# A change to a kernel

A Trainium2 kernel in raw Bass for eight cores. Each change is traced through the code before it is run; then its result is given, and at the end why.

## The inputs

From the reference program:

~~~python
kernel_name = 'mk_recurrent_d1_jaxref_2048_1ffdc4'
~~~

The reference program's inputs, by name, type and shape, before any split over the cores:

~~~text
L0_attn_x: float32 [8, 2048, 2048]
L0_attn_Wqkv: float32 [2048, 6144]
L0_attn_bqkv: float32 [6144]
L0_attn_Wo: float32 [2048, 2048]
L0_attn_bo: float32 [2048]
L0_ffn_router_weight: float32 [16, 2048]
L0_ffn_e_bias: float32 [16]
L0_ffn_w_up: float32 [16, 2048, 1024]
L0_ffn_w_down: float32 [16, 1024, 2048]
L0_ffn_shared_up: float32 [2048, 4096]
L0_ffn_shared_down: float32 [4096, 2048]
~~~

## The kernel

This version passes the check below. Parts that the changes do not touch are left out, as marked.

~~~python
import math
from contextlib import ExitStack
import numpy as np
import concourse.bass as bass
import concourse.mybir as mybir
from concourse.bass_utils import run_bass_kernel_spmd
F32 = mybir.dt.float32
BF16 = mybir.dt.bfloat16
I32 = mybir.dt.int32
AF = mybir.ActivationFunctionType
ALU = mybir.AluOpType
AX = mybir.AxisListType
S = 2048
DM = 2048
NH, HS = 16, 128
NE = 16
IM = 1024
NT = 16
NX = 4
RSQ = 1.0 / math.sqrt(HS)
NSLOT = 47
RANK_AT = 37
ONEHOT_AT = 87
class K:
    pass
def declare(nc, ctx):
    k = K()
    k.nc = nc
    def din(name, shape):
        return nc.dram_tensor(name, shape, F32, kind="ExternalInput").ap()
# ... lines 31 to 35 left out
    k.rw_d = din("rw", [NE, DM])
# ... lines 37 to 41 left out
    k.out_d = nc.dram_tensor("out", [S, DM], F32, kind="ExternalOutput").ap()
    k.xn_d = nc.dram_tensor("xn_scr", [S, DM], BF16, kind="Internal").ap()
    k.y_d = nc.dram_tensor("y_scr", [NSLOT * 128, DM], F32, kind="Internal").ap()
    k.o_d = nc.dram_tensor("o_scr", [NH * HS, S], BF16, kind="Internal").ap()
    k.g_d = nc.dram_tensor("g_scr", [S, DM], BF16, kind="Internal").ap()
    def sb(name, shape, dt):
        return ctx.enter_context(nc.sbuf_tensor(name, shape, dt)).ap()
    k.xnT = sb("xn_sb", [128, NT, DM], BF16)
    k.big = sb("big_sb", [128, NT, DM], BF16)
    wk = sb("wk_sb", [128, 36864], BF16)
    k.idf = sb("ident_f", [128, 128], F32)
    k.idb = sb("ident_b", [128, 128], BF16)
    k.mask = sb("mask_add", [128, 128], BF16)
    k.ob2 = sb("o_stage", [128, 2, 256], BF16)
    k.rwT = sb("rwT", [128, NT, NE], F32)
    k.bq_cols = sb("bq_cols", [128, 48], F32)
    k.bq_sc = sb("bq_sc", [128, NH], F32)
    k.ebias = sb("ebias_bc", [128, NE], F32)
    k.utri = sb("utri", [128, 128], BF16)
    k.ones = sb("ones", [128, 128], BF16)
    k.pos_i = sb("pos_i", [128, 2, NT], I32)
    k.w12 = sb("w12", [128, 2, NT], F32)
    k.logits = sb("logits", [128, NT, NE], F32)
    k.r = sb("relu", [128, 512], F32)
    k.st = sb("stats", [128, 32], F32)
    def ps(name, shape, dt):
        return ctx.enter_context(nc.psum_tensor(name, shape, dt)).ap()
    k.psA = ps("psA", [128, 512], F32)
    k.psB = ps("psB", [128, 512], F32)
    k.psAB = [k.psA, k.psB]
    k.psC = ps("psC", [128, 2048], F32)
    k.psD = ps("psD", [128, 1024], BF16)
    psE = ps("psE", [128, 512], F32)
    k.psE = psE
    k.psO = [psE[:, 0:256], psE[:, 256:512]]
    def view(off, shape, dt):
        n = math.prod(shape[1:]) * (2 if dt == BF16 else 4)
        a = wk[:, off // 2:(off + n) // 2]
        if dt != BF16:
            a = a.bitcast(dt)
        if len(shape) == 3:
            a = a.rearrange("p (a b) -> p a b", b=shape[2])
        if len(shape) == 4:
            a = a.rearrange("p (a b c) -> p a b c", b=shape[2], c=shape[3])
        return a
    k.xb = [view(0, [128, DM], F32), view(8192, [128, DM], F32)]
    k.xn = [view(16384, [128, DM], F32), view(24576, [128, DM], F32)]
    k.dump = [view(32768, [128, DM], F32), view(43008, [128, DM], F32)]
    k.xt32 = [view(40960, [128, 256], F32), view(41984, [128, 256], F32)]
    k.cstage = view(68736, [128, 128], F32)[0:16]
    k.bstage = view(69248, [128, 128], F32)[0:48]
    k.rst = view(69760, [128, 2, 128], F32)[0:16]
    k.q = view(0, [128, S], BF16)
    k.kk = view(4096, [128, S], BF16)
    k.v = view(8192, [128, NT, HS], BF16)
    k.expS = view(12288, [128, S], F32)
    k.A = view(20480, [128, S], BF16)
    k.at = view(24576, [128, NT, 256], BF16)
    k.slab = [view(56448 + c * 4096, [128, NT, 128], BF16) for c in range(3)]
    k.y = view(32768, [128, DM], F32)
    k.xg = [view(40960, [128, DM], BF16), view(45056, [128, DM], BF16)]
    k.a = view(49152, [128, IM], BF16)
    k.idx = view(51200, [128, NSLOT, 8], I32)
    k.tok = view(52736, [128, NSLOT], I32)
    k.aT = view(54272, [128, 8, 128], BF16)
    k.xgT = view(68736, [128, NT, 128], BF16)
    bigf = k.big.rearrange("p a b -> p (a b)")
    k.wU = bigf[:, 0:16384].rearrange("p (a b) -> p a b", b=DM)
    k.wD = bigf[:, 16384:32768].rearrange("p (a b) -> p a b", b=DM)
    rt = bigf.bitcast(F32)
    def table(i, n=256):
        return rt[:, i * 256:i * 256 + n]
    k.T = [table(i) for i in range(24)]
    k.ohA = [rt[:, 6144 + c * 2048:8192 + c * 2048].rearrange("p (t q) -> p t q", q=128) for c in range(2)]
    k.ohB = [rt[:, 10240 + c * 1024:10240 + c * 1024 + NT * NSLOT].rearrange("p (t s) -> p t s", s=NSLOT) for c in range(2)]
    k.cmp = rt[:, 12288:12288 + NSLOT * NE].rearrange("p (s e) -> p s e", e=NE)
    k.iop = rt[:, 13312:13440]
    k.tokid = rt[:, 13440:13456]
    k.iu = rt[:, 13456:13472]
    k.ios = rt[:, 13472:13472 + NSLOT]
    k.gidxm = rt[:, 13520:13524]
    k.eidxm = rt[:, 13524:13540]
    k.k128 = rt[:, 13540:13556]
    k.es = rt[:, 13568:13568 + NSLOT]
    k.sk = rt[:, 13616:13616 + NSLOT]
    k.base = rt[:, 13664:13664 + NSLOT]
# ... lines 128 to 141 left out
    def sem(name):
        return ctx.enter_context(nc.semaphore(name))
    k.s_const = sem("s_const")
    k.d_ebias, k.d_bq = sem("d_ebias"), sem("d_bq")
    k.d_rst = [sem("d_rst0"), sem("d_rst1")]
    k.s_bqT, k.s_bqc, k.s_rwTp, k.s_rwT = sem("s_bqT"), sem("s_bqc"), sem("s_rwTp"), sem("s_rwT")
    k.d_x = [sem("d_x0"), sem("d_x1")]
    k.s_ln, k.s_sq, k.s_lnv, k.s_rs, k.s_xn = sem("s_ln"), sem("s_sq"), sem("s_lnv"), sem("s_rs"), sem("s_xn")
    k.s_tx, k.s_xnT, k.s_xt32, k.s_rt = sem("s_tx"), sem("s_xnT"), sem("s_xt32"), sem("s_rt")
    k.s_cst, k.s_lgT, k.s_lg = sem("s_cst"), sem("s_lgT"), sem("s_lg")
    k.s_sig, k.s_r, k.s_rank, k.s_tok, k.s_tab = sem("s_sig"), sem("s_r"), sem("s_rank"), sem("s_tok"), sem("s_tab")
    k.d_xnd = [sem("d_xnd0"), sem("d_xnd1")]
    k.d_xg, k.d_y = [sem("d_xg0"), sem("d_xg1")], [sem("d_y0"), sem("d_y1")]
# ... lines 155 to 170 left out
def groups(i):
    return [(r0, min(8, i + 1 - r0)) for r0 in range(0, i + 1, 8)]
def places(n):
    for c in range(12):
        if c % 2 == 1:
            yield c
    for i in range(NT + 1):
        yield 12 + 2 * i
        if i >= 4:
            yield 13 + 2 * i
def place_parts():
    table, p = {}, 0
    for n in range(NH):
        for w in places(n):
            if (n, w) >= (0, 12 + 2 * 8) and p < NSLOT * 11:
                table[n, w] = (p // 11, p % 11)
                p += 1
    assert p == NSLOT * 11, p
    return table
PARTS = place_parts()
# ... lines 191 to 207 left out
T_NO = count_transposes()
def last_group(n, i):
    return T_NO["p", n, i, len(groups(i)) - 1]
def up_source(k, e, ic):
    return k.shup_d[:, e * IM + ic * 128:e * IM + (ic + 1) * 128]
def down_source(k, e, half):
    return k.shdn_d[e * IM + half * 512:e * IM + half * 512 + 512, :]
def prog_pool(k, g):
# ... lines 216 to 224 left out
    def iota(out, pattern, base, mult):
        g.iota(out, pattern=pattern, base=base, channel_multiplier=mult,
               allow_small_or_imprecise_dtypes=True).then_inc(k.s_const, 1)
# ... lines 228 to 243 left out
    for c in range(3):
        for h in range(2):
            src = k.wqkv_d[:, ((c + 2) % 3) * DM:((c + 2) % 3) * DM + 128].rearrange("(ht p) c2 -> p ht c2", p=128)
            g.dma_start(k.slab[c][:, h * 8:h * 8 + 8, :], src[:, h * 8:h * 8 + 8, :]).then_inc(k.d_sl[c], 16)
    for tt in range(NT):
        g.wait_ge(k.s_xn, tt + 1)
        g.dma_start(k.xn_d[tt * 128:(tt + 1) * 128, :], k.xn[tt % 2]).then_inc(k.d_xnd[tt % 2], 16)
    def load_slab(n, c):
        if n > 0:
            g.wait_ge(k.s_qk, (n - 1) * 12 + 4 * (c + 1))
            g.wait_ge(k.d_sl[c], 32 * n)
        col = ((c + 2) % 3) * DM + n * 128
        src = k.wqkv_d[:, col:col + 128].rearrange("(ht p) c2 -> p ht c2", p=128)
        for h in range(2):
            g.dma_start(k.slab[c][:, h * 8:h * 8 + 8, :], src[:, h * 8:h * 8 + 8, :]).then_inc(k.d_sl[c], 16)
    def gather_rows(s):
        if s >= 2:
            g.wait_ge(k.s_tf, T_NO["x", s - 2, 1] + 1)
            g.wait_ge(k.d_xg[s % 2], 16 * (s // 2))
        g.indirect_dma_start(out=k.xg[s % 2], out_offset=None, in_=k.xn_d,
                             in_offset=bass.IndirectOffsetOnAxis(ap=k.tok[:, s:s + 1], axis=0),
                             bounds_check=r_tok, oob_is_err=False).then_inc(k.d_xg[s % 2], 16)
    up_rows = k.wup_d.rearrange("e (h two) c -> (e h) (two c)", two=2)
    dn_rows = k.wdn_d.rearrange("e i h -> (e i) h")
    def gather_up(s, h):
        if s > 0:
            g.wait_ge(k.s_u1, 4 * (s - 1) + 3 + h)
        for cc in range(4 * h, 4 * h + 4):
            g.indirect_dma_start(out=k.wU[:, cc, :], out_offset=None, in_=up_rows,
                                 in_offset=bass.IndirectOffsetOnAxis(ap=k.idx[:, s, cc:cc + 1], axis=0),
                                 bounds_check=r_w, oob_is_err=False).then_inc(k.d_wu[h], 16)
    def gather_down(s):
        if s > 0:
            g.wait_ge(k.s_d2, 4 * s)
        for ii in range(8):
            g.indirect_dma_start(out=k.wD[:, ii, :], out_offset=None, in_=dn_rows,
                                 in_offset=bass.IndirectOffsetOnAxis(ap=k.idx[:, s, ii:ii + 1], axis=0),
                                 bounds_check=r_w, oob_is_err=False).then_inc(k.d_wd, 16)
    def slot_loads(s, j):
        if j == 1 and s + 2 < NSLOT:
            gather_rows(s + 2)
        if s + 1 < NSLOT:
            if j == 4:
                gather_up(s + 1, 0)
            if j == 5:
                gather_up(s + 1, 1)
            if j == 10:
                gather_down(s + 1)
# ... lines 292 to 307 left out
    def load_up(G, ic):
        u = G * 8 + ic
        b = u % 2
        if u >= 2:
            g.wait_ge(k.s_up, 2 * (u - 2) + 2)
        src = up_source(k, G % NX, ic).rearrange("(ht p) c -> p ht c", p=128)
        for h in range(2):
            if u >= 2:
                g.wait_ge(k.d_up[b][h], 16 * (u // 2))
            g.dma_start(k.wup[b][:, h * 8:h * 8 + 8, :], src[:, h * 8:h * 8 + 8, :]).then_inc(k.d_up[b][h], 16)
# ... lines 318 to 324 left out
    for G in range(2 * NX):
        load_up(G, 0)
        load_up(G, 1)
        for h in range(2):
# ... lines 329 to 331 left out
            src = down_source(k, G % NX, h).rearrange("(ii p) h -> p ii h", p=128)
            g.dma_start(k.wdn[:, h * 4:h * 4 + 4, :], src).then_inc(k.d_dn[h], 16)
        if G % NX == 0:
            for i in range(G // NX * 16, G // NX * 16 + 16):
# ... lines 336 to 338 left out
                g.indirect_dma_start(out=k.rg, out_offset=None, in_=k.y_d,
                                     in_offset=bass.IndirectOffsetOnAxis(ap=k.pos_i[:, i % 2, i // 2:i // 2 + 1], axis=0),
                                     bounds_check=r_y, oob_is_err=False).then_inc(k.d_rg, 16)
                if i % 16 in (4, 8, 12):
                    load_up(G, 1 + i % 16 // 4)
# ... lines 344 to 347 left out
    for q4 in range(4):
        g.dma_start(k.xnT[:, q4 * 4:q4 * 4 + 4, :], wo[:, q4 * 4:q4 * 4 + 4, :]).then_inc(k.d_wo, 16)
    g.wait_ge(k.d_wo, 64)
def prog_sp(k, s):
    s.dma_start(k.ebias, k.ebias_d.rearrange("(o n) -> o n", o=1).partition_broadcast(128)).then_inc(k.d_ebias, 16)
    s.dma_start(k.bstage, k.bqkv_d.rearrange("(a b) -> a b", b=128)).then_inc(k.d_bq, 16)
    for ht in range(NT):
        if ht >= 2:
            s.wait_ge(k.s_rwTp, ht - 1)
        s.dma_start(k.rst[:, ht % 2, :], k.rw_d[:, ht * 128:(ht + 1) * 128]).then_inc(k.d_rst[ht % 2], 16)
    for tt in range(NT):
        if tt >= 2:
            s.wait_ge(k.s_xn, tt - 1)
        s.dma_start(k.xb[tt % 2], k.x_d[tt * 128:(tt + 1) * 128, :]).then_inc(k.d_x[tt % 2], 16)
    def store_y(slot, h):
        s.wait_ge(k.s_y, 4 * slot + 2 * h + 2)
        s.dma_start(k.y_d[slot * 128:(slot + 1) * 128, h * 1024:h * 1024 + 1024],
                    k.y[:, h * 1024:h * 1024 + 1024]).then_inc(k.d_y[h], 16)
    for n in range(NH):
        for w in range(12 + 2 * (NT + 1)):
            if (n, w) in PARTS and PARTS[n, w][1] in (8, 10):
                slot, j = PARTS[n, w]
                store_y(slot, (j - 8) // 2)
            if w > 16 and w % 4 == 1:
                p = (w - 17) // 4
                P = n * 8 + p
                s.wait_ge(k.s_O, P + 1)
                s.dma_start(k.o_d[n * HS:(n + 1) * HS, p * 256:p * 256 + 256],
                            k.ob2[:, P % 2, :]).then_inc(k.d_o[P % 2], 16)
    for H in range(2):
        for tt in range(8):
            gt = H * 8 + tt
            s.wait_ge(k.s_g, gt + 1)
            s.dma_start(k.g_d[gt * 128:(gt + 1) * 128, :], k.gst).then_inc(k.d_g, 16)
    s.wait_ge(k.d_g, 256)
    s.dma_start(k.big, k.o_d.rearrange("(n p) t -> p n t", p=HS)).then_inc(k.d_or, 16)
    s.wait_ge(k.s_acc, 2 * NX * 16)
    s.wait_ge(k.s_dn, 2 * NX * 16)
    s.dma_start(k.Bo, k.bo_d.rearrange("(o n) -> o n", o=1).partition_broadcast(128)).then_inc(k.d_Bo, 16)
    for tt in range(NT):
        j = tt % 2
        if tt >= 2:
            s.wait_ge(k.s_ob, 2 * (tt - 1))
            s.wait_ge(k.d_ox[j], 16 * (tt // 2))
            s.wait_ge(k.d_gl[j], 16 * (tt // 2))
            s.wait_ge(k.s_gf, tt - 1)
        s.dma_start(k.oxb[j], k.x_d[tt * 128:(tt + 1) * 128, :]).then_inc(k.d_ox[j], 16)
        s.dma_start(k.gld[j], k.g_d[tt * 128:(tt + 1) * 128, :]).then_inc(k.d_gl[j], 16)
        if tt >= 1:
            store_out(k, s, tt - 1)
    store_out(k, s, NT - 1)
    s.wait_ge(k.d_out[0], 16 * 8)
    s.wait_ge(k.d_out[1], 16 * 8)
def store_out(k, s, tt):
    s.wait_ge(k.s_ob, 2 * (tt + 1))
    s.dma_start(k.out_d[tt * 128:(tt + 1) * 128, :], k.ob[tt % 2]).then_inc(k.d_out[tt % 2], 16)
def prog_pe(k, t):
    t.wait_ge(k.s_const, 16)
    t.wait_ge(k.d_bq, 16)
    t.transpose(k.psA[:, 0:48], k.bstage, k.idf[0:48, 0:48]).then_inc(k.s_bqT, 1)
    for ht in range(NT):
        t.wait_ge(k.d_rst[ht % 2], 16 * (ht // 2 + 1))
        if ht > 0:
            t.wait_ge(k.s_rwT, ht)
        t.transpose(k.psB[:, 0:16], k.rst[:, ht % 2, :], k.idf[0:16, 0:16]).then_inc(k.s_rwTp, 1)
    t.wait_ge(k.s_bqc, 1)
    t.wait_ge(k.s_rwT, NT)
    for tp in range(8):
        t.wait_ge(k.s_xn, 2 * tp + 2)
        for ht in range(NT):
            i = tp * NT + ht
            pc = k.psC[:, (ht % 4) * 512:(ht % 4) * 512 + 512]
            if i >= 4:
                t.wait_ge(k.s_xt32, i - 3)
            t.transpose(pc[:, 0:128], k.xn[0][:, ht * 128:(ht + 1) * 128], k.idf)
            t.transpose(pc[:, 128:256], k.xn[1][:, ht * 128:(ht + 1) * 128], k.idf).then_inc(k.s_tx, 1)
            t.wait_ge(k.s_xt32, i + 1)
            if ht == 0 and tp > 0:
                t.wait_ge(k.s_cst, 2 * tp)
            t.matmul(k.psA[0:16, 0:256], k.rwT[:, ht, :], k.xt32[ht % 2],
                     start=(ht == 0), stop=(ht == NT - 1)).then_inc(k.s_rt, 1)
        for j in range(2):
            t.wait_ge(k.s_cst, 2 * tp + j + 1)
            if tp + j > 0:
                t.wait_ge(k.s_lg, 2 * tp + j)
            t.transpose(k.psB[:, 0:16], k.cstage, k.idf[0:16, 0:16]).then_inc(k.s_lgT, 1)
    def ranks():
        t.wait_ge(k.s_r, RANK_AT)
        t.wait_ge(k.s_lg, NT)
        t.wait_ge(k.s_cst, NT)
        t.matmul(k.psA[:, 0:256], k.utri, k.T[14].bitcast(BF16)[:, 0:256], start=True, stop=True)
        t.matmul(k.psB[:, 0:256], k.ones, k.T[14].bitcast(BF16)[:, 0:256], start=True, stop=True).then_inc(k.s_rank, 1)
    def token_table():
        t.wait_ge(k.s_r, ONEHOT_AT)
        for c in range(2):
            for tt in range(NT):
                mm = t.matmul(k.psE[:, 0:NSLOT], k.ohA[c][:, tt, :], k.ohB[c][:, tt, :],
                              start=(c + tt == 0), stop=(c == 1 and tt == NT - 1))
        mm.then_inc(k.s_tok, 1)
    def to_bank(no, blocks):
        if no > 0:
            t.wait_ge(k.s_tc, no)
        for b, block in enumerate(blocks):
            mm = t.transpose(k.psD[:, b * 128:b * 128 + 128], block, k.idb)
        mm.then_inc(k.s_tf, 1)
    def slot_part(s, j):
        if j < 2:
            t.wait_ge(k.d_xg[s % 2], 16 * (s // 2 + 1))
            rows = k.xg[s % 2].rearrange("p (cc q par) -> p cc par q", par=2, q=128)
            to_bank(T_NO["x", s, j], [rows[:, b // 2, b % 2, :] for b in range(8 * j, 8 * j + 8)])
        elif j < 6:
            c, h = (j - 2) // 2, j % 2
            if j == 2:
                t.wait_ge(k.s_tc, T_NO["x", s, 1] + 1)
                if s == 0:
                    t.wait_ge(k.s_tab, 1)
            if s > 0 and h == 0:
                t.wait_ge(k.s_y, 4 * s - 1 + c)
            t.wait_ge(k.d_wu[h], 64 * (s + 1))
            for b in range(8 * h, 8 * h + 8):
                mm = t.matmul(k.psAB[c], k.xgT[:, b, :],
                              k.wU[:, b // 2, b % 2 * 1024 + c * 512:b % 2 * 1024 + c * 512 + 512],
                              start=(b == 0), stop=(b == NT - 1))
            mm.then_inc(k.s_u1, 1)
        elif j == 6:
            t.wait_ge(k.s_a, 2 * (s + 1))
            to_bank(T_NO["a", s], [k.a[:, b * 128:b * 128 + 128] for b in range(8)])
        else:
            c = j - 7
            t.wait_ge(k.s_tc, T_NO["a", s] + 1)
            t.wait_ge(k.d_wd, 128 * (s + 1))
            if c >= 2:
                t.wait_ge(k.s_y, 4 * s + c - 1)
            for ii in range(8):
                mm = t.matmul(k.psAB[c % 2], k.aT[:, ii, :], k.wD[:, ii, c * 512:c * 512 + 512],
                              start=(ii == 0), stop=(ii == 7))
            mm.then_inc(k.s_d2, 1)
    t.wait_ge(k.s_xnT, 128)
    t.wait_ge(k.s_xt32, 128)
    for n in range(NH):
        for c in range(12):
            if c % 4 == 0:
# ... lines 490 to 494 left out
            for ht in range(NT):
                mm = t.matmul(k.psC[:, c % 4 * 512:c % 4 * 512 + 512], k.slab[c // 4][:, ht, :],
                              k.xnT[:, ht, c % 4 * 512:c % 4 * 512 + 512], start=(ht == 0), stop=(ht == NT - 1))
            mm.then_inc(k.s_qk, 1)
            if n == 0 and c == 5:
                ranks()
# ... lines 501 to 504 left out
        for i in range(NT + 1):
# ... lines 506 to 525 left out
            if i >= 2 and i % 2 == 0:
                p = i // 2 - 1
                P = n * 8 + p
# ... lines 529 to 539 left out
    for H in range(2):
        for e in range(NX):
            G = H * NX + e
# ... lines 543 to 558 left out
            for tt in range(8):
                for hh in range(2):
# ... lines 561 to 563 left out
                    for hc in range(2):
                        for ii in range(8):
                            mm = t.matmul(k.psC[:, hh * 1024 + hc * 512:hh * 1024 + hc * 512 + 512],
                                          k.Ae[:, ii, tt * 128:tt * 128 + 128],
                                          k.wdn[:, ii, hh * 1024 + hc * 512:hh * 1024 + hc * 512 + 512],
                                          start=(ii == 0), stop=(ii == 7))
                    mm.then_inc(k.s_dn, 1)
    t.wait_ge(k.d_wo, 64)
    t.wait_ge(k.d_or, 16)
    for tt in range(NT):
        for hh in range(2):
# ... lines 575 to 577 left out
            for hc in range(2):
                c0 = hh * 1024 + hc * 512
                for ht in range(NT):
                    mm = t.matmul(k.psC[:, c0:c0 + 512], k.big[:, ht, tt * 128:tt * 128 + 128],
                                  k.xnT[:, ht, c0:c0 + 512], start=(ht == 0), stop=(ht == NT - 1))
            mm.then_inc(k.s_op, 1)
def prog_act(k, a):
    st = k.st
    for tp in range(8):
        for j in range(2):
            tt = tp * 2 + j
            o = j * 5
            a.wait_ge(k.d_x[j], 16 * (tp + 1))
            a.activation(k.dump[j], k.xb[j], AF.Square, accum_out=st[:, o + 1:o + 2]).then_inc(k.s_sq, 1)
            a.wait_ge(k.s_ln, 7 * tt + 6)
            a.activation(st[:, o + 3:o + 4], st[:, o + 2:o + 3], AF.Ln).then_inc(k.s_lnv, 1)
            a.wait_ge(k.s_lnv, tt + 1)
            a.activation(st[:, o + 3:o + 4], st[:, o + 3:o + 4], AF.Exp, scale=-0.5).then_inc(k.s_rs, 1)
            a.wait_ge(k.s_ln, 7 * tt + 7)
            if tp > 0:
                a.wait_ge(k.s_tx, 16 * tp)
                a.wait_ge(k.d_xnd[j], 16 * tp)
            a.activation(k.xn[j], k.xb[j], AF.Identity, bias=st[:, o + 4:o + 5],
                         scale=st[:, o + 3:o + 4]).then_inc(k.s_xn, 1)
        for ht in range(NT):
            i = tp * NT + ht
            a.wait_ge(k.s_xnT, i + 1)
            if i >= 2:
                a.wait_ge(k.s_rt, i - 1)
            a.activation(k.xt32[ht % 2], k.psC[:, (ht % 4) * 512:(ht % 4) * 512 + 256],
                         AF.Identity).then_inc(k.s_xt32, 1)
    a.wait_ge(k.s_lg, NT)
    a.activation(k.T[0], k.logits.rearrange("p a b -> p (a b)"), AF.Sigmoid).then_inc(k.s_sig, 1)
    def slot_part(s, j):
        if j < 2:
            a.wait_ge(k.s_tf, T_NO["x", s, j] + 1)
            if s > 0:
                a.wait_ge(k.s_u1, 4 * s)
            a.activation(k.xgT[:, j * 8:j * 8 + 8, :].rearrange("p a b -> p (a b)"), k.psD,
                         AF.Identity).then_inc(k.s_tc, 1)
        if j in (3, 5):
            c = (j - 3) // 2
            a.wait_ge(k.s_u1, 4 * s + 2 * c + 2)
            if s + c > 0:
                a.wait_ge(k.s_a, 2 * s + c)
            a.activation(k.r, k.psAB[c], AF.Relu).then_inc(k.s_r1, 1)
        if j >= 7:
            c = j - 7
            a.wait_ge(k.s_d2, 4 * s + c + 1)
            if s > 0:
                a.wait_ge(k.d_y[c // 2], 16 * s)
            a.activation(k.y[:, c * 512:c * 512 + 512], k.psAB[c % 2], AF.Identity).then_inc(k.s_y, 1)
# ... lines 630 to 632 left out
    for n in range(NH):
# ... lines 634 to 648 left out
        for i in range(NT + 1):
# ... lines 650 to 660 left out
            if i >= 2 and i % 2 == 0:
                P = n * 8 + i // 2 - 1
# ... lines 663 to 669 left out
    for H in range(2):
        for e in range(NX):
            G = H * NX + e
# ... lines 673 to 683 left out
        for tt in range(8):
# ... lines 685 to 689 left out
    for tt in range(NT):
# ... lines 691 to 695 left out
def route(k, v):
    n = 0
    T = k.T
    def t3(x):
        return x.rearrange("p (t e) -> p t e", e=NE)
    def t4(x):
        return x.rearrange("p (t g e) -> p t g e", g=4, e=4)
    def g3(x):
        return x[:, 0:64].rearrange("p (t g) -> p t g", g=4)
    def across(x, like):
        return x.unsqueeze(2).to_broadcast(list(like.shape))
    def down(x, like):
        return x.unsqueeze(1).to_broadcast(list(like.shape))
    def after():
        if n > 0:
            v.wait_ge(k.s_r, n)
    def done(ins):
        nonlocal n
        n += 1
        ins.then_inc(k.s_r, 1)
    def tt_(out, a, b, op):
        after()
        done(v.tensor_tensor(out, a, b, op=op))
    def ts_(out, a, s1, s2, op0, **kw):
        after()
        done(v.tensor_scalar(out, a, s1, s2, op0=op0, **kw))
    def red(out, a, op):
        after()
        done(v.tensor_reduce(out, a, axis=AX.X, op=op))
    def stt(out, a, sc, b, op0, op1):
        after()
        done(v.scalar_tensor_tensor(out, a, sc, b, op0=op0, op1=op1))
    def copy(out, a):
        after()
        done(v.tensor_copy(out, a))
    def first_max(hit, vec, idxm, m, tmp, like):
        red(m, vec, ALU.max)
        tt_(tmp, vec, across(m, like), ALU.is_ge)
        tt_(tmp, tmp, down(idxm, like), ALU.mult)
        red(m, tmp, ALU.min)
        tt_(hit, down(idxm, like), across(m, like), ALU.is_equal)
# ... lines 737 to 775 left out
    for tt in range(1, NT):
# ... lines 777 to 784 left out
    done(v.tensor_tensor_scan(end, one, slots, 0.0, op0=ALU.mult, op1=ALU.add))
# ... lines 786 to 816 left out
    after()
    v.tensor_copy(k.tok, k.psE[:, 0:NSLOT]).then_inc(k.s_tab, 1)
def prog_dve(k, v):
    st = k.st
    v.wait_ge(k.s_bqT, 1)
    v.tensor_copy(k.bq_cols, k.psA[:, 0:48]).then_inc(k.s_bqc, 1)
    v.wait_ge(k.s_bqc, 1)
    v.tensor_scalar(k.bq_sc, k.bq_cols[:, 0:16], RSQ, None, op0=ALU.mult).then_inc(k.s_bqc, 1)
    for ht in range(NT):
        v.wait_ge(k.s_rwTp, ht + 1)
        v.tensor_copy(k.rwT[:, ht, :], k.psB[:, 0:16]).then_inc(k.s_rwT, 1)
    for tp in range(8):
        for j in range(2):
            tt = tp * 2 + j
            o = j * 5
            n = 7 * tt
            v.wait_ge(k.d_x[j], 16 * (tp + 1))
            v.reduce_sum(st[:, o:o + 1], k.xb[j], axis=AX.X, negate=True).then_inc(k.s_ln, 1)
            v.wait_ge(k.s_ln, n + 1)
            v.tensor_scalar(st[:, o:o + 1], st[:, o:o + 1], 1.0 / DM, None, op0=ALU.mult).then_inc(k.s_ln, 1)
            v.wait_ge(k.s_sq, tt + 1)
            v.tensor_scalar(st[:, o + 1:o + 2], st[:, o + 1:o + 2], 1.0 / DM, None, op0=ALU.mult).then_inc(k.s_ln, 1)
            v.wait_ge(k.s_ln, n + 3)
            v.tensor_tensor(st[:, o + 2:o + 3], st[:, o:o + 1], st[:, o:o + 1], op=ALU.mult).then_inc(k.s_ln, 1)
            v.wait_ge(k.s_ln, n + 4)
            v.tensor_tensor(st[:, o + 2:o + 3], st[:, o + 1:o + 2], st[:, o + 2:o + 3], op=ALU.subtract).then_inc(k.s_ln, 1)
            v.wait_ge(k.s_ln, n + 5)
            v.tensor_scalar(st[:, o + 2:o + 3], st[:, o + 2:o + 3], 1e-5, None, op0=ALU.add).then_inc(k.s_ln, 1)
            v.wait_ge(k.s_rs, tt + 1)
            v.tensor_tensor(st[:, o + 4:o + 5], st[:, o:o + 1], st[:, o + 3:o + 4], op=ALU.mult).then_inc(k.s_ln, 1)
        for ht in range(NT):
            i = tp * NT + ht
            v.wait_ge(k.s_tx, i + 1)
            v.tensor_copy(k.xnT[:, ht, tp * 256:tp * 256 + 256],
                          k.psC[:, (ht % 4) * 512:(ht % 4) * 512 + 256]).then_inc(k.s_xnT, 1)
        v.wait_ge(k.s_rt, 16 * (tp + 1))
        for j in range(2):
            if tp + j > 0:
                v.wait_ge(k.s_lgT, 2 * tp + j)
            v.tensor_copy(k.cstage, k.psA[0:16, j * 128:j * 128 + 128]).then_inc(k.s_cst, 1)
            v.wait_ge(k.s_lgT, 2 * tp + j + 1)
            v.tensor_copy(k.logits[:, tp * 2 + j, :], k.psB[:, 0:16]).then_inc(k.s_lg, 1)
    v.wait_ge(k.d_ebias, 16)
    v.wait_ge(k.s_const, 16)
    route(k, v)
    def slot_part(s, j):
        if j in (3, 5):
            c = (j - 3) // 2
            v.wait_ge(k.s_r1, 2 * s + c + 1)
            if s > 0:
                v.wait_ge(k.s_tf, T_NO["a", s - 1] + 1)
            v.tensor_tensor(k.a[:, c * 512:c * 512 + 512], k.r, k.r, op=ALU.mult).then_inc(k.s_a, 1)
        if j == 6:
            v.wait_ge(k.s_tf, T_NO["a", s] + 1)
            if s > 0:
                v.wait_ge(k.s_d2, 4 * s)
            v.tensor_copy(k.aT.rearrange("p a b -> p (a b)"), k.psD).then_inc(k.s_tc, 1)
    for n in range(NH):
        for c in range(12):
            if (n, c) in PARTS:
                slot_part(*PARTS[n, c])
        for i in range(NT + 1):
# ... lines 879 to 885 left out
            for g in range(2):
# ... lines 887 to 893 left out
                elif g < len(groups(i - 1)):
                    r0, nb = groups(i - 1)[g]
                    P = n * 8 + (i - 1) // 2
# ... lines 897 to 910 left out
    for H in range(2):
        for e in range(NX):
            G = H * NX + e
# ... lines 914 to 938 left out
    for tt in range(NT):
# ... lines 940 to 954 left out
def build_program():
    nc = bass.Bass("TRN2", target_bir_lowering=False)
    with ExitStack() as ctx:
        k = declare(nc, ctx)
        k.s_oa = ctx.enter_context(nc.semaphore("s_oa"))
        blk = ctx.enter_context(nc.Block())
        @blk.tensor
        def _(t):
            prog_pe(k, t)
        @blk.scalar
        def _(a):
            prog_act(k, a)
        @blk.vector
        def _(v):
            prog_dve(k, v)
        @blk.gpsimd
        def _(g):
            prog_pool(k, g)
        @blk.sync
        def _(s):
            prog_sp(k, s)
    return nc
# ... lines 977 to 997 left out
~~~

## The check

Each version is built for the chip and then run in the instruction-level simulator with its race detector on. The run must end, and the outputs must be finite and agree with the reference within bounds. A version can fail by a data race, a semaphore race, a deadlock, NaN or inf, wrong values, a read of memory that it has not written, or a refusal by the build. The simulator fills memory that was never written with NaN and refuses most reads of bytes that still belong to an earlier tile.

## Change 1, to the kernel above

~~~diff
--- before.py
+++ after.py
@@ -53,7 +53,7 @@
     k.idb = sb("ident_b", [128, 128], BF16)
     k.mask = sb("mask_add", [128, 128], BF16)
     k.ob2 = sb("o_stage", [128, 2, 256], BF16)
-    k.rwT = sb("rwT", [128, NT, NE], F32)
+    k.rwS = sb("rwS", [128, NT, 3 * NE], BF16)
     k.bq_cols = sb("bq_cols", [128, 48], F32)
     k.bq_sc = sb("bq_sc", [128, NH], F32)
     k.ebias = sb("ebias_bc", [128, NE], F32)
@@ -64,13 +64,20 @@
     k.logits = sb("logits", [128, NT, NE], F32)
     k.r = sb("relu", [128, 512], F32)
     k.st = sb("stats", [128, 32], F32)
+    k.mv = sb("mean_var", [128, 2, 4], F32)
+    k.bns = sb("bn", [128, 2, 24], F32)
     def ps(name, shape, dt):
         return ctx.enter_context(nc.psum_tensor(name, shape, dt)).ap()
     k.psA = ps("psA", [128, 512], F32)
     k.psB = ps("psB", [128, 512], F32)
+    k.psBT = k.psB.bitcast(BF16)
     k.psAB = [k.psA, k.psB]
     k.psC = ps("psC", [128, 2048], F32)
     k.psD = ps("psD", [128, 1024], BF16)
+    psCT = k.psC.bitcast(BF16)
+    k.psH = [psCT[:, h * 1024:h * 1024 + 1024] for h in range(2)]
+    k.psM = [psCT[:, 2048 + h * 1024:3072 + h * 1024] for h in range(2)]
+    k.psL = [k.psD, k.psBT]
     psE = ps("psE", [128, 512], F32)
     k.psE = psE
     k.psO = [psE[:, 0:256], psE[:, 256:512]]
@@ -86,26 +93,35 @@
         return a
     k.xb = [view(0, [128, DM], F32), view(8192, [128, DM], F32)]
     k.xn = [view(16384, [128, DM], F32), view(24576, [128, DM], F32)]
-    k.dump = [view(32768, [128, DM], F32), view(43008, [128, DM], F32)]
-    k.xt32 = [view(40960, [128, 256], F32), view(41984, [128, 256], F32)]
-    k.cstage = view(68736, [128, 128], F32)[0:16]
-    k.bstage = view(69248, [128, 128], F32)[0:48]
-    k.rst = view(69760, [128, 2, 128], F32)[0:16]
+    k.hi = [view(32768, [128, DM], BF16), view(36864, [128, DM], BF16)]
+    k.mid = [view(40960, [128, DM], BF16), view(45056, [128, DM], BF16)]
+    k.lo = [view(49152, [128, DM], BF16), view(53248, [128, DM], BF16)]
+    k.cstage = view(69632, [128, 512], F32)[0:48]
+    k.bstage = view(71680, [128, 128], F32)[0:48]
+    k.iop = view(72192, [128, 128], F32)
+    aux = view(72704, [128, 256], F32)
+    k.tokid, k.iu, k.k128, k.eidxm = aux[:, 0:16], aux[:, 16:32], aux[:, 32:48], aux[:, 48:64]
+    k.ios, k.gidxm = aux[:, 64:64 + NSLOT], aux[:, 112:116]
     k.q = view(0, [128, S], BF16)
     k.kk = view(4096, [128, S], BF16)
     k.v = view(8192, [128, NT, HS], BF16)
     k.expS = view(12288, [128, S], F32)
     k.A = view(20480, [128, S], BF16)
     k.at = view(24576, [128, NT, 256], BF16)
-    k.slab = [view(56448 + c * 4096, [128, NT, 128], BF16) for c in range(3)]
+    k.slab = [view(57344 + c * 4096, [128, NT, 128], BF16) for c in range(3)]
     k.y = view(32768, [128, DM], F32)
     k.xg = [view(40960, [128, DM], BF16), view(45056, [128, DM], BF16)]
     k.a = view(49152, [128, IM], BF16)
     k.idx = view(51200, [128, NSLOT, 8], I32)
     k.tok = view(52736, [128, NSLOT], I32)
     k.aT = view(54272, [128, 8, 128], BF16)
-    k.xgT = view(68736, [128, NT, 128], BF16)
+    k.xgT = view(69632, [128, NT, 128], BF16)
     bigf = k.big.rearrange("p a b -> p (a b)")
+    k.xmT = [bigf[:, b * 8192:b * 8192 + 8192].rearrange("p (a b) -> p a b", b=512) for b in range(2)]
+    k.xlT = [bigf[:, 16384 + b * 8192:24576 + b * 8192].rearrange("p (a b) -> p a b", b=512) for b in range(2)]
+    k.rst = bigf.bitcast(F32)[0:16, 12288:14336]
+    k.rwT = bigf.bitcast(F32)[:, 14336:14592].rearrange("p (a b) -> p a b", b=NE)
+    k.rwr = bigf.bitcast(F32)[:, 14592:14848].rearrange("p (a b) -> p a b", b=NE)
     k.wU = bigf[:, 0:16384].rearrange("p (a b) -> p a b", b=DM)
     k.wD = bigf[:, 16384:32768].rearrange("p (a b) -> p a b", b=DM)
     rt = bigf.bitcast(F32)
@@ -115,13 +131,6 @@
     k.ohA = [rt[:, 6144 + c * 2048:8192 + c * 2048].rearrange("p (t q) -> p t q", q=128) for c in range(2)]
     k.ohB = [rt[:, 10240 + c * 1024:10240 + c * 1024 + NT * NSLOT].rearrange("p (t s) -> p t s", s=NSLOT) for c in range(2)]
     k.cmp = rt[:, 12288:12288 + NSLOT * NE].rearrange("p (s e) -> p s e", e=NE)
-    k.iop = rt[:, 13312:13440]
-    k.tokid = rt[:, 13440:13456]
-    k.iu = rt[:, 13456:13472]
-    k.ios = rt[:, 13472:13472 + NSLOT]
-    k.gidxm = rt[:, 13520:13524]
-    k.eidxm = rt[:, 13524:13540]
-    k.k128 = rt[:, 13540:13556]
     k.es = rt[:, 13568:13568 + NSLOT]
     k.sk = rt[:, 13616:13616 + NSLOT]
     k.base = rt[:, 13664:13664 + NSLOT]
@@ -143,12 +152,14 @@
         return ctx.enter_context(nc.semaphore(name))
     k.s_const = sem("s_const")
     k.d_ebias, k.d_bq = sem("d_ebias"), sem("d_bq")
-    k.d_rst = [sem("d_rst0"), sem("d_rst1")]
+    k.d_rst = sem("d_rst")
     k.s_bqT, k.s_bqc, k.s_rwTp, k.s_rwT = sem("s_bqT"), sem("s_bqc"), sem("s_rwTp"), sem("s_rwT")
     k.d_x = [sem("d_x0"), sem("d_x1")]
-    k.s_ln, k.s_sq, k.s_lnv, k.s_rs, k.s_xn = sem("s_ln"), sem("s_sq"), sem("s_lnv"), sem("s_rs"), sem("s_xn")
-    k.s_tx, k.s_xnT, k.s_xt32, k.s_rt = sem("s_tx"), sem("s_xnT"), sem("s_xt32"), sem("s_rt")
-    k.s_cst, k.s_lgT, k.s_lg = sem("s_cst"), sem("s_lgT"), sem("s_lg")
+    k.s_ln, k.s_lnv, k.s_rs, k.s_hi, k.s_xn = sem("s_ln"), sem("s_lnv"), sem("s_rs"), sem("s_hi"), sem("s_xn")
+    k.s_res, k.s_mid, k.s_lo = sem("s_res"), sem("s_mid"), sem("s_lo")
+    k.s_hiT, k.s_midT, k.s_loT = sem("s_hiT"), sem("s_midT"), sem("s_loT")
+    k.s_hiE, k.s_midE, k.s_loE = sem("s_hiE"), sem("s_midE"), sem("s_loE")
+    k.s_rt, k.s_cst, k.s_lgT, k.s_lg = sem("s_rt"), sem("s_cst"), sem("s_lgT"), sem("s_lg")
     k.s_sig, k.s_r, k.s_rank, k.s_tok, k.s_tab = sem("s_sig"), sem("s_r"), sem("s_rank"), sem("s_tok"), sem("s_tab")
     k.d_xnd = [sem("d_xnd0"), sem("d_xnd1")]
     k.d_xg, k.d_y = [sem("d_xg0"), sem("d_xg1")], [sem("d_y0"), sem("d_y1")]
@@ -246,8 +257,10 @@
             src = k.wqkv_d[:, ((c + 2) % 3) * DM:((c + 2) % 3) * DM + 128].rearrange("(ht p) c2 -> p ht c2", p=128)
             g.dma_start(k.slab[c][:, h * 8:h * 8 + 8, :], src[:, h * 8:h * 8 + 8, :]).then_inc(k.d_sl[c], 16)
     for tt in range(NT):
-        g.wait_ge(k.s_xn, tt + 1)
-        g.dma_start(k.xn_d[tt * 128:(tt + 1) * 128, :], k.xn[tt % 2]).then_inc(k.d_xnd[tt % 2], 16)
+        g.wait_ge(k.s_mid, tt + 1)
+        if tt >= 2:
+            g.wait_ge(k.s_loT, 2 * (tt - 1))
+        g.tensor_tensor(k.lo[tt % 2], k.xn[tt % 2], k.mid[tt % 2], op=ALU.subtract).then_inc(k.s_lo, 1)
     def load_slab(n, c):
         if n > 0:
             g.wait_ge(k.s_qk, (n - 1) * 12 + 4 * (c + 1))
@@ -348,17 +361,21 @@
     for q4 in range(4):
         g.dma_start(k.xnT[:, q4 * 4:q4 * 4 + 4, :], wo[:, q4 * 4:q4 * 4 + 4, :]).then_inc(k.d_wo, 16)
     g.wait_ge(k.d_wo, 64)
+def store_hi(k, s, tt):
+    s.wait_ge(k.s_hi, tt + 1)
+    s.dma_start(k.xn_d[tt * 128:(tt + 1) * 128, :], k.hi[tt % 2]).then_inc(k.d_xnd[tt % 2], 16)
 def prog_sp(k, s):
+    s.dma_start(k.rst, k.rw_d).then_inc(k.d_rst, 16)
     s.dma_start(k.ebias, k.ebias_d.rearrange("(o n) -> o n", o=1).partition_broadcast(128)).then_inc(k.d_ebias, 16)
     s.dma_start(k.bstage, k.bqkv_d.rearrange("(a b) -> a b", b=128)).then_inc(k.d_bq, 16)
-    for ht in range(NT):
-        if ht >= 2:
-            s.wait_ge(k.s_rwTp, ht - 1)
-        s.dma_start(k.rst[:, ht % 2, :], k.rw_d[:, ht * 128:(ht + 1) * 128]).then_inc(k.d_rst[ht % 2], 16)
     for tt in range(NT):
         if tt >= 2:
             s.wait_ge(k.s_xn, tt - 1)
         s.dma_start(k.xb[tt % 2], k.x_d[tt * 128:(tt + 1) * 128, :]).then_inc(k.d_x[tt % 2], 16)
+        if tt >= 2:
+            store_hi(k, s, tt - 2)
+    store_hi(k, s, NT - 2)
+    store_hi(k, s, NT - 1)
     def store_y(slot, h):
         s.wait_ge(k.s_y, 4 * slot + 2 * h + 2)
         s.dma_start(k.y_d[slot * 128:(slot + 1) * 128, h * 1024:h * 1024 + 1024],
@@ -405,36 +422,64 @@
     t.wait_ge(k.s_const, 16)
     t.wait_ge(k.d_bq, 16)
     t.transpose(k.psA[:, 0:48], k.bstage, k.idf[0:48, 0:48]).then_inc(k.s_bqT, 1)
+    t.wait_ge(k.d_rst, 16)
     for ht in range(NT):
-        t.wait_ge(k.d_rst[ht % 2], 16 * (ht // 2 + 1))
-        if ht > 0:
-            t.wait_ge(k.s_rwT, ht)
-        t.transpose(k.psB[:, 0:16], k.rst[:, ht % 2, :], k.idf[0:16, 0:16]).then_inc(k.s_rwTp, 1)
+        mm = t.transpose(k.psB[:, ht * 16:ht * 16 + 16], k.rst[:, ht * 128:ht * 128 + 128], k.idf[0:16, 0:16])
+    mm.then_inc(k.s_rwTp, 1)
     t.wait_ge(k.s_bqc, 1)
-    t.wait_ge(k.s_rwT, NT)
-    for tp in range(8):
-        t.wait_ge(k.s_xn, 2 * tp + 2)
+    t.wait_ge(k.s_rwT, 6)
+    def part_T(bank, src, done):
+        for h in range(2):
+            for b in range(8):
+                mm = t.transpose(bank[h][:, b * 128:b * 128 + 128],
+                                 src[:, (h * 8 + b) * 128:(h * 8 + b) * 128 + 128], k.idb)
+            mm.then_inc(done, 1)
+    def hi_T(tt):
+        t.wait_ge(k.s_hi, tt + 1)
+        if tt > 0:
+            t.wait_ge(k.s_hiE, 2 * tt)
+        part_T(k.psH, k.hi[tt % 2], k.s_hiT)
+    def logits_of(g):
+        t.wait_ge(k.s_hiE, 8 * (g + 1))
+        t.wait_ge(k.s_midE, 8 * (g + 1))
+        t.wait_ge(k.s_loE, 8 * (g + 1))
+        if g > 0:
+            t.wait_ge(k.s_cst, g)
         for ht in range(NT):
-            i = tp * NT + ht
-            pc = k.psC[:, (ht % 4) * 512:(ht % 4) * 512 + 512]
-            if i >= 4:
-                t.wait_ge(k.s_xt32, i - 3)
-            t.transpose(pc[:, 0:128], k.xn[0][:, ht * 128:(ht + 1) * 128], k.idf)
-            t.transpose(pc[:, 128:256], k.xn[1][:, ht * 128:(ht + 1) * 128], k.idf).then_inc(k.s_tx, 1)
-            t.wait_ge(k.s_xt32, i + 1)
-            if ht == 0 and tp > 0:
-                t.wait_ge(k.s_cst, 2 * tp)
-            t.matmul(k.psA[0:16, 0:256], k.rwT[:, ht, :], k.xt32[ht % 2],
-                     start=(ht == 0), stop=(ht == NT - 1)).then_inc(k.s_rt, 1)
-        for j in range(2):
-            t.wait_ge(k.s_cst, 2 * tp + j + 1)
-            if tp + j > 0:
-                t.wait_ge(k.s_lg, 2 * tp + j)
-            t.transpose(k.psB[:, 0:16], k.cstage, k.idf[0:16, 0:16]).then_inc(k.s_lgT, 1)
+            t.matmul(k.psA[0:48, :], k.rwS[:, ht, :], k.xlT[g % 2][:, ht, :], start=(ht == 0), stop=False)
+            t.matmul(k.psA[0:48, :], k.rwS[:, ht, :], k.xmT[g % 2][:, ht, :], start=False, stop=False)
+            mm = t.matmul(k.psA[0:48, :], k.rwS[:, ht, :], k.xnT[:, ht, g * 512:g * 512 + 512],
+                          start=False, stop=(ht == NT - 1))
+        mm.then_inc(k.s_rt, 1)
+    def logits_T(g):
+        t.wait_ge(k.s_cst, g + 1)
+        if g > 0:
+            t.wait_ge(k.s_lg, g)
+        for j in range(4):
+            mm = t.transpose(k.psE[:, j * 48:j * 48 + 48], k.cstage[:, j * 128:j * 128 + 128], k.idf[0:48, 0:48])
+        mm.then_inc(k.s_lgT, 1)
+    hi_T(0)
+    for tt in range(NT + 1):
+        if tt > 0:
+            t.wait_ge(k.s_lo, tt)
+            if tt > 1:
+                t.wait_ge(k.s_loE, 2 * (tt - 1))
+            part_T(k.psL, k.lo[(tt - 1) % 2], k.s_loT)
+        if tt + 1 < NT:
+            hi_T(tt + 1)
+        if tt < NT:
+            t.wait_ge(k.s_mid, tt + 1)
+            if tt > 0:
+                t.wait_ge(k.s_midE, 2 * tt)
+            part_T(k.psM, k.mid[tt % 2], k.s_midT)
+        if tt > 0 and tt % 4 == 0:
+            logits_of(tt // 4 - 1)
+        if tt > 1 and tt % 4 == 1:
+            logits_T(tt // 4 - 1)
+    logits_T(3)
     def ranks():
         t.wait_ge(k.s_r, RANK_AT)
-        t.wait_ge(k.s_lg, NT)
-        t.wait_ge(k.s_cst, NT)
+        t.wait_ge(k.s_lg, 4)
         t.matmul(k.psA[:, 0:256], k.utri, k.T[14].bitcast(BF16)[:, 0:256], start=True, stop=True)
         t.matmul(k.psB[:, 0:256], k.ones, k.T[14].bitcast(BF16)[:, 0:256], start=True, stop=True).then_inc(k.s_rank, 1)
     def token_table():
@@ -482,8 +527,6 @@
                 mm = t.matmul(k.psAB[c % 2], k.aT[:, ii, :], k.wD[:, ii, c * 512:c * 512 + 512],
                               start=(ii == 0), stop=(ii == 7))
             mm.then_inc(k.s_d2, 1)
-    t.wait_ge(k.s_xnT, 128)
-    t.wait_ge(k.s_xt32, 128)
     for n in range(NH):
         for c in range(12):
             if c % 4 == 0:
@@ -583,30 +626,42 @@
             mm.then_inc(k.s_op, 1)
 def prog_act(k, a):
     st = k.st
-    for tp in range(8):
-        for j in range(2):
-            tt = tp * 2 + j
-            o = j * 5
-            a.wait_ge(k.d_x[j], 16 * (tp + 1))
-            a.activation(k.dump[j], k.xb[j], AF.Square, accum_out=st[:, o + 1:o + 2]).then_inc(k.s_sq, 1)
-            a.wait_ge(k.s_ln, 7 * tt + 6)
-            a.activation(st[:, o + 3:o + 4], st[:, o + 2:o + 3], AF.Ln).then_inc(k.s_lnv, 1)
-            a.wait_ge(k.s_lnv, tt + 1)
-            a.activation(st[:, o + 3:o + 4], st[:, o + 3:o + 4], AF.Exp, scale=-0.5).then_inc(k.s_rs, 1)
-            a.wait_ge(k.s_ln, 7 * tt + 7)
-            if tp > 0:
-                a.wait_ge(k.s_tx, 16 * tp)
-                a.wait_ge(k.d_xnd[j], 16 * tp)
-            a.activation(k.xn[j], k.xb[j], AF.Identity, bias=st[:, o + 4:o + 5],
-                         scale=st[:, o + 3:o + 4]).then_inc(k.s_xn, 1)
-        for ht in range(NT):
-            i = tp * NT + ht
-            a.wait_ge(k.s_xnT, i + 1)
-            if i >= 2:
-                a.wait_ge(k.s_rt, i - 1)
-            a.activation(k.xt32[ht % 2], k.psC[:, (ht % 4) * 512:(ht % 4) * 512 + 256],
-                         AF.Identity).then_inc(k.s_xt32, 1)
-    a.wait_ge(k.s_lg, NT)
+    def root(tt):
+        mv = k.mv[:, tt % 2, :]
+        a.wait_ge(k.s_ln, 7 * tt + 6)
+        a.activation(mv[:, 2:3], mv[:, 1:2], AF.Ln).then_inc(k.s_lnv, 1)
+        a.wait_ge(k.s_lnv, tt + 1)
+        a.activation(mv[:, 2:3], mv[:, 2:3], AF.Exp, scale=-0.5).then_inc(k.s_rs, 1)
+    def normal(tt):
+        mv = k.mv[:, tt % 2, :]
+        a.wait_ge(k.s_ln, 7 * tt + 7)
+        if tt >= 2:
+            a.wait_ge(k.s_hiT, 2 * (tt - 1))
+            a.wait_ge(k.d_xnd[tt % 2], 16 * (tt // 2))
+        a.activation(k.hi[tt % 2], k.xb[tt % 2], AF.Identity, bias=mv[:, 3:4], scale=mv[:, 2:3]).then_inc(k.s_hi, 1)
+        if tt >= 2:
+            a.wait_ge(k.s_lo, tt - 1)
+        a.activation(k.xn[tt % 2], k.xb[tt % 2], AF.Identity, bias=mv[:, 3:4], scale=mv[:, 2:3]).then_inc(k.s_xn, 1)
+    root(0)
+    root(1)
+    normal(0)
+    for tt in range(NT):
+        if tt + 1 < NT:
+            normal(tt + 1)
+        a.wait_ge(k.s_res, tt + 1)
+        if tt >= 2:
+            a.wait_ge(k.s_midT, 2 * (tt - 1))
+        a.activation(k.mid[tt % 2], k.xn[tt % 2], AF.Identity).then_inc(k.s_mid, 1)
+        if tt + 2 < NT:
+            root(tt + 2)
+        g, c = tt // 4, tt % 4 * 128
+        for h in range(2):
+            a.wait_ge(k.s_midT, 2 * tt + h + 1)
+            if g >= 2:
+                a.wait_ge(k.s_rt, g - 1)
+            a.activation(k.xmT[g % 2][:, h * 8:h * 8 + 8, c:c + 128],
+                         k.psM[h].rearrange("p (a b) -> p a b", b=128), AF.Identity).then_inc(k.s_midE, 1)
+    a.wait_ge(k.s_lg, 4)
     a.activation(k.T[0], k.logits.rearrange("p a b -> p (a b)"), AF.Sigmoid).then_inc(k.s_sig, 1)
     def slot_part(s, j):
         if j < 2:
@@ -822,40 +877,71 @@
     v.tensor_copy(k.bq_cols, k.psA[:, 0:48]).then_inc(k.s_bqc, 1)
     v.wait_ge(k.s_bqc, 1)
     v.tensor_scalar(k.bq_sc, k.bq_cols[:, 0:16], RSQ, None, op0=ALU.mult).then_inc(k.s_bqc, 1)
-    for ht in range(NT):
-        v.wait_ge(k.s_rwTp, ht + 1)
-        v.tensor_copy(k.rwT[:, ht, :], k.psB[:, 0:16]).then_inc(k.s_rwT, 1)
-    for tp in range(8):
-        for j in range(2):
-            tt = tp * 2 + j
-            o = j * 5
-            n = 7 * tt
-            v.wait_ge(k.d_x[j], 16 * (tp + 1))
-            v.reduce_sum(st[:, o:o + 1], k.xb[j], axis=AX.X, negate=True).then_inc(k.s_ln, 1)
-            v.wait_ge(k.s_ln, n + 1)
-            v.tensor_scalar(st[:, o:o + 1], st[:, o:o + 1], 1.0 / DM, None, op0=ALU.mult).then_inc(k.s_ln, 1)
-            v.wait_ge(k.s_sq, tt + 1)
-            v.tensor_scalar(st[:, o + 1:o + 2], st[:, o + 1:o + 2], 1.0 / DM, None, op0=ALU.mult).then_inc(k.s_ln, 1)
-            v.wait_ge(k.s_ln, n + 3)
-            v.tensor_tensor(st[:, o + 2:o + 3], st[:, o:o + 1], st[:, o:o + 1], op=ALU.mult).then_inc(k.s_ln, 1)
-            v.wait_ge(k.s_ln, n + 4)
-            v.tensor_tensor(st[:, o + 2:o + 3], st[:, o + 1:o + 2], st[:, o + 2:o + 3], op=ALU.subtract).then_inc(k.s_ln, 1)
-            v.wait_ge(k.s_ln, n + 5)
-            v.tensor_scalar(st[:, o + 2:o + 3], st[:, o + 2:o + 3], 1e-5, None, op0=ALU.add).then_inc(k.s_ln, 1)
-            v.wait_ge(k.s_rs, tt + 1)
-            v.tensor_tensor(st[:, o + 4:o + 5], st[:, o:o + 1], st[:, o + 3:o + 4], op=ALU.mult).then_inc(k.s_ln, 1)
-        for ht in range(NT):
-            i = tp * NT + ht
-            v.wait_ge(k.s_tx, i + 1)
-            v.tensor_copy(k.xnT[:, ht, tp * 256:tp * 256 + 256],
-                          k.psC[:, (ht % 4) * 512:(ht % 4) * 512 + 256]).then_inc(k.s_xnT, 1)
-        v.wait_ge(k.s_rt, 16 * (tp + 1))
-        for j in range(2):
-            if tp + j > 0:
-                v.wait_ge(k.s_lgT, 2 * tp + j)
-            v.tensor_copy(k.cstage, k.psA[0:16, j * 128:j * 128 + 128]).then_inc(k.s_cst, 1)
-            v.wait_ge(k.s_lgT, 2 * tp + j + 1)
-            v.tensor_copy(k.logits[:, tp * 2 + j, :], k.psB[:, 0:16]).then_inc(k.s_lg, 1)
+    v.wait_ge(k.s_rwTp, 1)
+    v.tensor_copy(k.rwT.rearrange("p a b -> p (a b)"), k.psB[:, 0:256]).then_inc(k.s_rwT, 1)
+    v.wait_ge(k.s_rwT, 1)
+    v.tensor_copy(k.rwS[:, :, 0:16], k.rwT).then_inc(k.s_rwT, 1)
+    v.wait_ge(k.s_rwT, 2)
+    v.tensor_tensor(k.rwr, k.rwT, k.rwS[:, :, 0:16], op=ALU.subtract).then_inc(k.s_rwT, 1)
+    v.wait_ge(k.s_rwT, 3)
+    v.tensor_copy(k.rwS[:, :, 16:32], k.rwr).then_inc(k.s_rwT, 1)
+    v.wait_ge(k.s_rwT, 4)
+    v.tensor_tensor(k.rwr, k.rwr, k.rwS[:, :, 16:32], op=ALU.subtract).then_inc(k.s_rwT, 1)
+    v.wait_ge(k.s_rwT, 5)
+    v.tensor_copy(k.rwS[:, :, 32:48], k.rwr).then_inc(k.s_rwT, 1)
+    def moments(tt):
+        mv, bn = k.mv[:, tt % 2, :], k.bns[:, tt % 2, :]
+        n = 7 * tt
+        v.wait_ge(k.d_x[tt % 2], 16 * (tt // 2 + 1))
+        if tt >= 2:
+            v.wait_ge(k.s_xn, tt - 1)
+        for c in range(4):
+            v.bn_stats(bn[:, c * 6:c * 6 + 6], k.xb[tt % 2][:, c * 512:c * 512 + 512]).then_inc(k.s_ln, 1)
+        v.wait_ge(k.s_ln, n + 4)
+        v.bn_aggr(mv[:, 0:2], bn).then_inc(k.s_ln, 1)
+        v.wait_ge(k.s_ln, n + 5)
+        v.tensor_scalar(mv[:, 1:2], mv[:, 1:2], 1e-5, None, op0=ALU.add).then_inc(k.s_ln, 1)
+    def offset(tt):
+        mv = k.mv[:, tt % 2, :]
+        v.wait_ge(k.s_rs, tt + 1)
+        v.scalar_tensor_tensor(mv[:, 3:4], mv[:, 0:1], -1.0, mv[:, 2:3], op0=ALU.mult, op1=ALU.mult).then_inc(k.s_ln, 1)
+    def logits_of(g):
+        v.wait_ge(k.s_rt, g + 1)
+        if g > 0:
+            v.wait_ge(k.s_lgT, g)
+        v.tensor_copy(k.cstage, k.psA[0:48, :]).then_inc(k.s_cst, 1)
+        v.wait_ge(k.s_lgT, g + 1)
+        v.tensor_reduce(k.logits[:, g * 4:g * 4 + 4, :],
+                        k.psE[:, 0:192].rearrange("p (t q e) -> p t e q", q=3, e=NE), axis=AX.X,
+                        op=ALU.add).then_inc(k.s_lg, 1)
+    moments(0)
+    moments(1)
+    offset(0)
+    offset(1)
+    for tt in range(NT + 1):
+        g, c = tt // 4, tt % 4 * 128
+        if tt < NT:
+            v.wait_ge(k.s_xn, tt + 1)
+            v.tensor_tensor(k.xn[tt % 2], k.xn[tt % 2], k.hi[tt % 2], op=ALU.subtract).then_inc(k.s_res, 1)
+            for h in range(2):
+                v.wait_ge(k.s_hiT, 2 * tt + h + 1)
+                v.tensor_copy(k.xnT[:, h * 8:h * 8 + 8, tt * 128:tt * 128 + 128],
+                              k.psH[h].rearrange("p (a b) -> p a b", b=128)).then_inc(k.s_hiE, 1)
+        if tt + 2 < NT:
+            moments(tt + 2)
+        if tt > 0:
+            g, c = (tt - 1) // 4, (tt - 1) % 4 * 128
+            for h in range(2):
+                v.wait_ge(k.s_loT, 2 * (tt - 1) + h + 1)
+                if g >= 2:
+                    v.wait_ge(k.s_rt, g - 1)
+                v.tensor_copy(k.xlT[g % 2][:, h * 8:h * 8 + 8, c:c + 128],
+                              k.psL[h].rearrange("p (a b) -> p a b", b=128)).then_inc(k.s_loE, 1)
+        if tt + 2 < NT:
+            offset(tt + 2)
+        if tt > 1 and tt % 4 == 1:
+            logits_of(tt // 4 - 1)
+    logits_of(3)
     v.wait_ge(k.d_ebias, 16)
     v.wait_ge(k.s_const, 16)
     route(k, v)
~~~

### Trace

1. The diff in order.
 - declare: `rwT` [128,NT,16] F32 is replaced by `rwS` [128,NT,48] BF16; `mv` and `bns` are added.
 - PSUM views: `psBT`, `psH`, `psM`, `psL` over psB, psC and psD.
 - wk views: `hi`, `mid`, `lo`, `cstage`, `bstage`, `iop`, `aux`; the slabs and `xgT` move up.
 - big views: `xmT`, `xlT`, `rst`, `rwT`, `rwr`. The constant tables leave `rt` for `iop`'s own view and `aux`.
 - Semaphores: `s_sq`, `s_tx`, `s_xnT`, `s_xt32` and the `d_rst` pair go; one `d_rst` and the hi/mid/lo families come.
 - Pool: the xn store becomes a subtract into `lo`.
 - SP: one `rst` load, and `store_hi`.
 - PE: batched router transposes, `part_T`, `hi_T`, `logits_of`, `logits_T`.
 - ACT: `root`, `normal`, mid and its evacuation.
 - DVE: the router split, `moments`, `offset`, the residual, evacuations and logits.

2. Space. Do the new views collide inside wk, whose size is 36864*2 = 73728 bytes? `lo[1]` ends at 53248+4096 = 57344, where the slabs start; the slabs end at 69632, `cstage` at 71680, `bstage` at 72192, `iop` at 72704, and `aux` at 73728. It ends exactly at the boundary. Total per partition of the printed tensors: 65536+65536+73728 = 204800 for the three big ones. The small ones are 512+256+256+1024+1536+192+64+64+256+256+128+128+1024+2048+128+32+192 = 8096. The sum is 212896, against 208 KiB = 212992 (the Trainium skill's SBUF page gives about 208 KiB usable after the descriptor scratch). It fits by 96 bytes on the printed lines; `declare` is partly left out, so any further tensor there is not visible.

3. Router start. SP issues `s.dma_start(k.rst, k.rw_d)` with d_rst += 16, and PE has `t.wait_ge(k.d_rst, 16)`. Sixteen fp32 transposes of [16,128] write psB columns 0 to 255, and the last carries s_rwTp. PE matmuls complete in order, so one increment covers all sixteen. DVE waits s_rwTp 1, copies psB into `rwT`, then steps through s_rwT 1 to 5 with a wait before each dependent instruction, the in-place `rwr` subtract at 4 included. PE waits s_rwT 6, and six increments are printed. `rwT` and `rwr` lie at fp32 columns 14336 to 14848, `rst` at 12288 to 14336: disjoint. This closes.

4. First trip of the statistics on DVE, `moments(0)`, n = 0. It waits d_x[0] at 16, which SP's first x load supplies. The four `bn_stats` each carry `.then_inc(k.s_ln, 1)`: s_ln = 1, 2, 3, 4. `v.wait_ge(k.s_ln, n + 4)` needs 4 and passes. `bn_aggr` makes 5, `wait_ge(k.s_ln, n + 5)` passes, and the eps `tensor_scalar` makes 6. So `moments` adds six and `offset` adds the seventh of a row tile, which is where the base `n = 7 * tt` comes from.

5. Second trip. Are the seven increments of tile 0 in before tile 1 counts from 7? The printed calls are
 `moments(0)`, `moments(1)`, `offset(0)`, `offset(1)`.
 In `moments(1)`, n = 7. The wait on d_x[1] is met by SP's second x load, and the s_xn wait is skipped because tt < 2. The four `bn_stats` take s_ln from 6 to 7, 8, 9, 10. Then `v.wait_ge(k.s_ln, n + 4)` requires 11. The value is 10.

6. Can another increment supply the eleventh? Every printed s_ln increment in the new text is in `moments` or `offset`, both on DVE. `offset(0)` is behind the blocked wait on the same instruction stream, so it cannot issue. ACT's `root` increments s_lnv and s_rs only, and `normal` increments s_hi and s_xn. `prog_pool` and `route` are partly left out. Pool's printed uses are other semaphores, and `route` is called later on DVE, after the block. Nothing visible reaches 11.

7. What do the other engines do then? ACT: `root(0)` waits 7*0+6 = 6, passes, and posts s_rs = 1. `root(1)` waits 7+6 = 13 and stalls before `normal(0)`, so s_hi and s_xn stay 0. PE: `hi_T(0)` waits s_hi 1 and stalls. Pool: `g.wait_ge(k.s_mid, tt + 1)` stalls at 1. SP: loads x tiles 0 and 1, then waits s_xn >= 1 at tt = 2. No engine can proceed, and no timing changes this.

8. Would the removed layout have escaped? In the old loop the seven increments of one tile all preceded the next tile's, so base 7*tt agreed with the count. The two-tile prologue breaks that. In the steady state the order is `moments(tt + 2)` and then `offset(tt + 2)`, each tile whole, so from tile 2 the base is exact at 14. Only the prologue interleaves.

9. Remaining places, briefly: could anything fail before the stall? Executed by then are, among others, the constants, the bias and router transposes, the slab loads, x loads 0 and 1, and `root(0)`.
 - `root(0)` reads `mv[:, 1:2]` of half 0 after s_ln 6, which is posted by the eps write itself.
 - `moments(1)` writes the other halves of `mv` and `bns`, so it cannot overlap `root(0)`'s in-place Exp.
 - The Exp waits `k.s_lnv, tt + 1` before reading what Ln wrote.
 - The slab loads start at wk byte 57344, past `lo[1]`; `xb` occupies bytes 0 to 16383.
 - The constants in `aux` are read only by `route`, which is not reached.
 No earlier race is visible.

10. Legality of the later operands. Pool's subtract has F32 and BF16 SBUF inputs and an SBUF output, so PSUM is not touched by GpSimd. `psA[0:48, :]` is 512 fp32, exactly one bank, and its group opens with `start=(ht == 0)` on the first matmul only. bf16 transposes of 128 columns into `psH` and `psM` have even unit-step runs, so each element lands at its own address as the PSUM page describes. The logits reduce takes "p (t q e)" with 4*3*16 = 192 columns, matching the [128,4,16] output.

11. A later hazard worth a check: `xlT[1]` covers fp32 columns 12288 to 16384 of big, over `rst`, `rwT` and `rwr`. Its first write is for g = 1, on DVE, after the s_rwT chain and after `s_loT`, which PE posts only after its wait for s_rwT 6. This closes and in any case is not reached.

12. Weighing. The space is close but adds up to a fit on the printed lines, and no earlier fault is seen. The self-wait in `moments(1)`, 11 required against 10 possible, holds on every schedule and leaves all five engines waiting. The forecast is that the run hangs at the second tile's `bn_aggr`.

Verdict before the run: it deadlocks (chance of passing: 2 in 100).

### Result

The version was refused by the build.

~~~text
AssertionError: ran out of SBUF while allocating tensor bn (dt.float32[128, 2, 24]); need 192B, have 128B (base=229216, top=229344)
  line 1066, in kernel: nc = build_program()
  line 1044, in build_program: k = declare(nc, ctx)
  line 68, in declare: k.bns = sb("bn", [128, 2, 24], F32)
  line 48, in sb: return ctx.enter_context(nc.sbuf_tensor(name, shape, dt)).ap()
~~~

## Trying a fix

The build stops at `k.bns = sb("bn", [128, 2, 24], F32)`: 2 * 24 * 4 = 192 bytes are needed and 229344 - 229216 = 128 remain. The printed tensors before it take 212704 bytes; `rwS` added 512 and `mv` 32, so `bn` overruns by 64. Step 2 missed this because the allocator's usable range is smaller than 212992 bytes. A repair must house 192 bytes without growing SBUF. `aux` has 256 fp32 columns and names only 0 to 115; columns 128 to 175 hold `bns`, whose life ends before `xgT` covers `aux`. The build hid steps 5 to 7: `moments(1)` waits for `s_ln` 11 with 10 possible, since `offset(0)` follows it. Calling `offset(0)` first restores the base `7 * tt` that every `s_ln` wait uses.

~~~diff
--- before.py
+++ after.py
@@ -66,5 +66,4 @@
     k.st = sb("stats", [128, 32], F32)
     k.mv = sb("mean_var", [128, 2, 4], F32)
-    k.bns = sb("bn", [128, 2, 24], F32)
     def ps(name, shape, dt):
         return ctx.enter_context(nc.psum_tensor(name, shape, dt)).ap()
@@ -103,4 +102,5 @@
     k.tokid, k.iu, k.k128, k.eidxm = aux[:, 0:16], aux[:, 16:32], aux[:, 32:48], aux[:, 48:64]
     k.ios, k.gidxm = aux[:, 64:64 + NSLOT], aux[:, 112:116]
+    k.bns = aux[:, 128:176].rearrange("p (a b) -> p a b", b=24)
     k.q = view(0, [128, S], BF16)
     k.kk = view(4096, [128, S], BF16)
@@ -916,6 +916,6 @@
                         op=ALU.add).then_inc(k.s_lg, 1)
     moments(0)
+    offset(0)
     moments(1)
-    offset(0)
     offset(1)
     for tt in range(NT + 1):
~~~

With `bn` gone the printed tensors end at 229216, below 229344. `offset(0)` needs only `root(0)`, which needs `s_ln` 6, so the count is 7 before `moments(1)` takes it to 13, where `root(1)` waits. Later tiles already run six plus one. The new view is disjoint from the constants. Left-out allocations or early users of those `wk` bytes, and faults in the new bf16 split that the build hid, remain a moderate risk. Chance of passing: 82 in 100.

The patched version passed the check.

The run confirms that `declare` now fits and that all five programs end with outputs in bounds. It bears out `bns` in `aux`, the left-out users of those bytes included, but tested neither hunk alone and was not made on a chip. The patch cures both faults. It gives up the overlap of `moments(1)` with `root(0)` in the prologue; the statistics change is kept. No other printed place needs mending.

## Why change 1 failed

The rule that decides the case is the allocator's range, not the nominal size. Before the change the printed tensors took 212160 bytes of the 212832 that the range leaves them, so 672 were spare; the change added 736. The second rule concerns the deadlock behind the refusal: where every increment of a semaphore is on the waiting engine's own stream, as those of `s_ln` are on DVE, a wait can pass only if enough of them are issued before it. The old loop finished each tile's seven before starting the next.

On a chip. The build refuses this version, so no program exists and nothing reaches a chip.

The trace in hindsight. Step 2 went wrong, and step 12 leaned on it: it called the space a fit and forecast a hang in a run that the build never allowed. "It fits by 96 bytes on the printed lines" set a correct sum, 212896, against a nominal 208 KiB = 212992 that the Trainium skill gives only as approximate. The true room was 212832, 160 bytes less.

What should have stopped the step is in the code. The passing kernel's own list sums to 212160, which proves only that much room. The 736 added bytes went past that figure, with a margin smaller than the uncertainty of "about". No tensor in the left-out lines was needed for the overrun: every `sb` call up to `bn` is printed.

The deadlock of steps 5 to 7 recounts correctly, but it was never run, since `declare` fails before any engine program is built. The patched version calls `offset(0)` before `moments(1)`, so its passing run agrees with that count without testing the old order.

To carry over. When a change adds SBUF tensors to a kernel already within a few hundred bytes of about 208 KiB, compare the added bytes with the room that the passing version proves, and treat a margin of 96 bytes against an approximate limit as unproven rather than as a fit. A refusal by the build clears nothing behind it, so mend a counted deadlock in the same patch.
